# A change to a kernel

A Trainium2 kernel in raw Bass. Each change is traced through the code before it is run; then its result is given, and at the end why.

## The inputs

The reference program's inputs, by name, type and shape:

~~~text
x: float32 [8, 256, 128]
ctx_1024: float32 [8, 256, 128]
mask_BxS_ik0: int32 [8, 256]
mask_Bx1x1xS2_ff0: float32 [8, 1, 1, 256]
L0_ffn_W1: float32 [512, 128]
L0_ffn_b1: float32 [512]
L0_ffn_W2: float32 [128, 512]
L0_ffn_b2: float32 [128]
L1_xattn_Wq: float32 [128, 1024]
L1_xattn_Wkv: float32 [128, 2048]
L1_xattn_Wout: float32 [1024, 128]
L1_xattn_bout: float32 [128]
L1_ffn_bn_gamma: float32 [128]
L1_ffn_bn_beta: float32 [128]
L1_ffn_w_q: float32 [2048, 128]
L1_ffn_keys_p: float32 [8, 32, 2, 128]
L1_ffn_down: float32 [8192, 128]
L1_ffn_up: float32 [8192, 128]
L2_xattn_Wq: float32 [128, 128]
L2_xattn_bq: float32 [128]
L2_xattn_Wk: float32 [128, 128]
L2_xattn_bk: float32 [128]
L2_xattn_Wv: float32 [128, 128]
L2_xattn_bv: float32 [128]
L2_xattn_Wo: float32 [128, 128]
L2_xattn_bo: float32 [128]
L2_ffn_w_red: float32 [128, 16]
L2_ffn_wg: float32 [8, 16]
L2_ffn_W1: float32 [8, 128, 256]
L2_ffn_b1: float32 [8, 256]
L2_ffn_W2: float32 [8, 256, 128]
L2_ffn_b2: float32 [8, 128]
L3_xattn_Wq: float32 [128, 1024]
L3_xattn_Wk: float32 [128, 1024]
L3_xattn_Wv: float32 [128, 1024]
L3_xattn_Wo: float32 [1024, 128]
L3_ffn_gate_w: float32 [8, 128]
L3_ffn_we_gate: float32 [8, 128, 128]
L3_ffn_we_up: float32 [8, 128, 128]
L3_ffn_we_down: float32 [8, 128, 128]
L3_ffn_ws_gate: float32 [256, 128]
L3_ffn_ws_up: float32 [256, 128]
L3_ffn_ws_down: float32 [128, 256]
~~~

## The kernel

This version passes the check below. Parts that the changes do not touch are left out, as marked.

~~~python
from contextlib import ExitStack
import concourse.bass as bass
from concourse import mybir
from concourse.alu_op_type import AluOpType as ALU
ACT = mybir.ActivationFunctionType
AX = mybir.AxisListType.X
F32 = mybir.dt.float32
BF16 = mybir.dt.bfloat16
I32 = mybir.dt.int32
U32 = mybir.dt.uint32
P = 128
D = 128
BATCH, SEQ = 8, 256
TOKENS = BATCH * SEQ
TILES = TOKENS // P
# ... lines 16 to 21 stand in the diff
EPS = 1e-5
PENALTY = 1.0e6
RSQRT_SEED = float(0x5F3759DF)
NEWTON = 3
LN_CHAIN = 4 * NEWTON
WIDE_LOADS = {"rows": 5, "keys": 4}
LAYERS = ["raw", "ffn0", "rows", "ffn1", "bias", "ffn2", "keys", "ffn3"]
def take_counts(layer, c):
    layer.ctx, layer.xn, layer.ln, layer.stat, layer.stages = c["ctx"], c["xn"], c["ln"], c["stat"], c["stages"]
class Wide:
    def __init__(self, kind, base, number):
        self.kind, self.wide, self.number = kind, True, number
        take_counts(self, base)
        self.pairs = number * BATCH * PAIRS
        self.batches, self.values = number * BATCH, number * BATCH * 4
        self.after = dict(base, ctx=base["ctx"] + BATCH, xn=base["xn"] + TPB * BATCH, ln=base["ln"] + BATCH,
                          stat=base["stat"] + 7 * BATCH, stages=base["stages"] + 1)
class Narrow:
    def __init__(self, kind, base, number):
        self.kind, self.wide, self.number = kind, False, number
        take_counts(self, base)
        self.after = dict(base, ctx=base["ctx"] + (BATCH if kind == "raw" else 0), xn=base["xn"] + TPB * BATCH, ln=base["ln"] + BATCH,
                          stat=base["stat"] + 7 * BATCH, stages=base["stages"] + 1)
# ... lines 45 to 48 left out
def known_below(g, n):
    return isinstance(g, int) and g < n
def build(nc, w, out, layers):
    with ExitStack() as ctx:
        def sb(name, shape, dt=F32):
            return ctx.enter_context(nc.sbuf_tensor("sb_" + name, shape, dt))
        def sem(name):
            return ctx.enter_context(nc.semaphore(name))
# ... lines 57 to 70 left out
        scratch = sb("scratch", [P, 2])
# ... lines 72 to 77 left out
        QT = sb("QT", [P, PAIRS, SEQ])
        KM = sb("KM", [P, PAIRS, 2, SEQ])
        VP = sb("VP", [P, TPB, HEADS, P])
        both = sb("both", [P, 4096])
        OT = sb("OT", [P, PAIRS, SEQ])
# ... lines 83 to 86 left out
        QA, OTN = OT[:, 0:4, :], OT[:, 4:8, :].rearrange("p a b -> p (a b)")
# ... lines 88 to 92 left out
        halves = xnT_all[:].rearrange("p (a n) -> p a n", a=2)
        ctxN = XO[:, 0:SEQ].rearrange("p (i d) -> p i d", i=TPB)
        heads_all = xn_all
        slabmask, oneat, notat = sb("slabmask", [P, 4]), sb("oneat", [P, 2]), sb("notat", [P, 2])
        ninv = sb("ninv", [P, 2, 4, 4])
        QK = KM
        PRW = both[:].rearrange("p (g h i k) -> p g h i k", g=4, h=2, i=TPB)
# ... lines 100 to 105 stand in the diff
        rowpen = sb("rowpen", [P, TILES])
        keymask = xn_all[:].rearrange("p a b -> p (a b)")
        W1ALL = sb("W1ALL", [P, 4096])
        WQ1, WK1, WV1 = (W1ALL[:, 1024 * i:1024 * i + 1024] for i in range(3))
        WO1 = W1ALL[:, 3072:4096].rearrange("p (j d) -> p j d", j=PAIRS)
        ctx_all = W1ALL[:, 0:TOKENS]
        values_all = W1ALL[:, TOKENS:2 * TOKENS].rearrange("p (t d) -> p t d", t=TILES)
        WQ3, WK3, WV3 = (sb(n, [P, 1024]) for n in ("WQ3", "WK3", "WV3"))
        WO3 = sb("WO3", [P, PAIRS, D])
# ... lines 115 to 118 left out
        psum = ctx.enter_context(nc.psum_tensor("bank", [P, 8 * GROUP], F32))
        bank = [psum[:, i * GROUP:(i + 1) * GROUP] for i in range(8)]
# ... lines 121 to 131 left out
        stage_done = sem("stage_done")
        stat_step = sem("stat_step")
        seed_ready = sem("seed_ready")
        newton_step = sem("newton_step")
        xn_ready = sem("xn_ready")
        ctx_ready = sem("ctx_ready")
        n_ln, n_xnT, n_kq, n_kq_out, n_vq = sem("n_ln"), sem("n_xnT"), sem("n_kq"), sem("n_kq_out"), sem("n_vq")
        n_km, n_ka, n_xa, n_vp, n_masks = sem("n_km"), sem("n_ka"), sem("n_xa"), sem("n_vp"), sem("n_masks")
        n_s, n_max, n_t, n_qa, n_st = sem("n_s"), sem("n_max"), sem("n_t"), sem("n_qa"), sem("n_st")
        n_exp, n_av, n_ot, n_back = sem("n_exp"), sem("n_av"), sem("n_ot"), sem("n_back")
# ... lines 142 to 148 stand in the diff
        w_qk, w_qk_out, w_v, w_v_out = sem("w_qk"), sem("w_qk_out"), sem("w_v"), sem("w_v_out")
        w_ln, w_ln_out, w_out, w_added = sem("w_ln"), sem("w_ln_out"), sem("w_out"), sem("w_added")
        biased = sem("biased")
        def own_wait(dve, cell=0):
            dve.memset(scratch[:, cell:cell + 1], 0.0)
        def seed(dve, variance, lo, hi, at):
            dve.tensor_scalar(veps[:, lo:hi], variance, EPS, None, ALU.add).then_inc(stat_step, 1)
            dve.tensor_scalar(vhalf[:, lo:hi], variance, EPS, -0.5, ALU.add, ALU.mult).then_inc(stat_step, 1)
# ... lines 157 to 160 left out
            dve.tensor_scalar(rstd[:, lo:hi].bitcast(I32), vbits[:, lo:hi], -1.0, RSQRT_SEED,
                              ALU.mult, ALU.add).then_inc(seed_ready, 1)
        S = dict(
            x=x, xn_all=xn_all, xnT_all=xnT_all, ident=ident, identB=identB, bank=bank, psum=psum, outT=outT, QT=QT, OT=OT,
            both=both, KM=KM, VP=VP, stats=stats, mv=mv, veps=veps, vbits=vbits, rstd=rstd,
            onesB=onesB, w_in=w_in, const_in=const_in, stat_step=stat_step,
            seed_ready=seed_ready, newton_step=newton_step, xn_ready=xn_ready, stage_done=stage_done,
            setup_done=setup_done, seed=seed, own_wait=own_wait)
        zero = {k: 0 for k in ("ctx", "xn", "ln", "stat", "stages")}
        kinds = LAYERS
        plan, now = [], zero
        for kind in kinds[:layers]:
            if kind.startswith("ffn"):
                plan.append(FeedForward(kind, now))
            elif kind in ("rows", "keys"):
# ... lines 176 to 180 left out
        for A in plan:
# ... lines 182 to 192 left out
        def _(sp):
# ... lines 194 to 210 left out
            for A in layers_attn:
                more = A is not layers_attn[-1]
                if A.kind == "keys":
                    sp.wait_ge(ffn.lnT_done, 3 * GROUPS)
                    sp.dma_start(keymask, w["keymask"].broadcast_to([P, TOKENS])).then_inc(keymask_in, 16)
                if A.kind == "bias":
                    sp.wait_ge(stage_done, A.stages - 1)
                    sp.dma_start(ctx_all, ctxT_v).then_inc(ctx_all_in, 16)
                    continue
                with sp.Fori(0, BATCH - 1) as b:
                    sp.wait_ge(ctx_ready, A.ctx + b + 1)
                    sp.dma_start(ctxT_in[:], ctxT_v[:, bass.ts(b + 1, SEQ)]).then_inc(ctx_in, 16)
# ... lines 223 to 237 left out
            for kind, pairs in layer_weights:
                sp.wait_ge(w_in[layer_of[kind]], 16 * (len(pairs) or ffn.n_loads(kind)))
# ... lines 240 to 243 left out
            if plan[-1].kind == "ffn3":
                for g in range(GROUPS):
                    sp.wait_ge(ffn.added[3], g + 2)
                    tiles = slice(TPG * g, TPG * g + TPG)
                    sp.dma_start(out[:, tiles, :], x[:, tiles, :]).then_inc(out_done, 16)
                sp.wait_ge(out_done, 16 * GROUPS)
            else:
                sp.wait_ge(stage_done, len(plan))
# ... lines 252 to 263 left out
        def narrow_tensor(pe, A):
# ... lines 265 to 300 left out
            def out_product(b, where):
                for i in range(TPB):
                    last = pe.matmul(where[:, i * D:(i + 1) * D], XO[:, SEQ + i * P:SEQ + (i + 1) * P], WO[:],
                                     start=True, stop=True)
                last.then_inc(n_out, 1)
            def scores(n, k):
# ... lines 307 to 321 left out
                for r in range(4):
                    rows = slice(32 * r, 32 * r + 32)
# ... lines 324 to 344 left out
            def turned_scores(b, k):
                if k == 0:
# ... lines 347 to 353 left out
                    for half_ in range(2):
                        for r in range(4):
                            rows = slice(32 * r, 32 * r + 32)
# ... lines 357 to 359 left out
                else:
                    pe.wait_ge(n_exp, 3 * A.g(b) + k)
                    half_ = k - 1
                    for r in range(4):
                        rows = slice(32 * r, 32 * r + 32)
# ... lines 365 to 371 left out
            def weighted(b, half_):
                pe.wait_ge(n_exp, 3 * A.g(b) + 2 + half_)
                if half_ == 0:
                    pe.wait_ge(n_vp, A.g(b) + 1)
                    if b + 1 < BATCH:
                        pe.wait_ge(n_half, 3 * A.g(b + 1) + 3)
                    if b >= 1:
                        pe.wait_ge(n_ot, 2 * A.g(b - 1) + 2)
                    if biased_kind and 2 <= b < BATCH - 1:
                        pe.wait_ge(n_added, b - 1)
                whole, rest = narrow_slot(b, 1 + half_), narrow_slot(b, 0)
                for s in range(2):
                    slab = 2 * half_ + s
                    for r in range(4):
                        pe.matmul(bank[half_][32 * r:32 * r + 32, s * SEQ:(s + 1) * SEQ], VPN[:, b % 2, 0, slab, r, :],
                                  whole[:, r, s * SEQ:(s + 1) * SEQ], start=True, stop=False)
                    for r in range(4):
                        last = pe.matmul(bank[half_][32 * r:32 * r + 32, s * SEQ:s * SEQ + P],
                                         VPN[:, b % 2, 1, slab, r, :], rest[:, r, slab * P:(slab + 1) * P],
                                         start=False, stop=True)
                last.then_inc(n_av, 1)
# ... lines 393 to 403 left out
            if A.stages:
                pe.wait_ge(stage_done, A.stages)
# ... lines 406 to 451 left out
        def narrow_scalar(act, A):
            biased_kind = A.kind == "bias"
            def norm_out(m):
                act.wait_ge(n_ln, A.lns(m))
                if biased_kind:
# ... lines 457 to 461 left out
                    act.activation(XO[:, 0:width], bank[2][:, 0:width], ACT.Copy).then_inc(n_xnT, 1)
                else:
                    if m >= 2:
                        act.wait_ge(n_s, 3 * A.g(m - 2) + 3)
                    act.activation(QTN[:, m % 2, :], bank[2][:, 0:SEQ], ACT.Copy).then_inc(n_xnT, 1)
            def ahead_of_all():
# ... lines 468 to 472 left out
                for n, home in enumerate(AHEAD):
                    act.wait_ge(pre_done, 4 + n + 1)
                    act.activation(values_all[:, TPG * n:TPG * n + TPG, :],
                                   bank[home][:].rearrange("p (t d) -> p t d", t=TPG), ACT.Copy).then_inc(pre_out, 1)
            def queries(m):
# ... lines 478 to 480 left out
                act.activation(QTN[:, m % 2, :], bank[3][:, 0:SEQ], ACT.Identity, bias=bq2[:]).then_inc(n_kq_out, 1)
            def copy_half(n, k):
# ... lines 483 to 486 left out
                act.activation(halves[:, at % 2, :], psum[:, 2 * GROUP:4 * GROUP], ACT.Copy).then_inc(n_copied, 1)
            def queries_out(b):
                for half_ in range(2):
# ... lines 490 to 492 left out
                    act.activation(QA[:, 2 * half_:2 * half_ + 2, :],
                                   bank[4 + half_][:].rearrange("p (s n) -> p s n", s=2), ACT.Copy).then_inc(n_qa, 1)
            def exps(b, k):
                act.wait_ge(n_st, 3 * A.g(b) + k + 1)
                user = b - 2 if k == 0 else b - 1
                if user >= 0:
                    act.wait_ge(n_av, 2 * A.g(user) + 2)
                act.activation(narrow_slot(b, k), score_banks(4), ACT.Exp, scale=8 ** -0.5).then_inc(n_exp, 1)
            def heads_out(b, half_):
                act.wait_ge(n_av, 2 * A.g(b) + half_ + 1)
                if b >= 1:
                    act.wait_ge(n_back, 2 * A.g(b - 1) + half_ + 1)
                act.activation(OTN[:, half_ * GROUP:(half_ + 1) * GROUP], bank[half_][:], ACT.Copy).then_inc(n_ot, 1)
            if biased_kind:
                ahead_of_all()
            if A.stages:
                act.wait_ge(stage_done, A.stages)
# ... lines 510 to 530 left out
            if biased_kind:
                for back in range(BATCH - 3, BATCH):
                    act.wait_ge(n_ln, A.lns(BATCH + back - (BATCH - 3)))
                    act.wait_ge(n_out, back)
                    act.activation(XO[:, SEQ:2 * SEQ], bank[2 + back % 2][:, SEQ:2 * SEQ], ACT.Copy).then_inc(n_xnT, 1)
        def narrow_vector(dve, A, following):
            biased_kind = A.kind == "bias"
            def normalise(m):
                dve.wait_ge(newton_step, LN_CHAIN * (A.ln + m + 1))
# ... lines 540 to 543 left out
                for i in range(TPB):
                    dve.tensor_scalar(xn[:, i, :], x[:, TPB * m + i, :], mv[:, i, 0:1], rstd[:, i:i + 1],
                                      ALU.subtract, ALU.mult).then_inc(xn_ready, 1)
# ... lines 547 to 559 left out
            def add_out(b, where):
                dve.wait_ge(n_out, b + 1)
                dve.wait_ge(n_biased, b + 1)
                xb = x[:, TPB * b:TPB * b + TPB, :]
                dve.tensor_tensor(xb, where[:, 0:SEQ].rearrange("p (i d) -> p i d", i=TPB), xb, ALU.add)\
                   .then_inc(n_added, 1)
            def maxima(n, k):
                at = 3 * A.g(n) + k
                dve.wait_ge(n_s, at + 1)
                if k == 0 and n >= 2:
                    dve.wait_ge(n_t, 2 * A.g(n - 2) + 2)
                reduce_half(n, k, 0, psum[:, 0:2 * GROUP]).then_inc(n_half, 1)
                dve.wait_ge(n_copied, at + 1)
                reduce_half(n, k, 2, halves[:, at % 2, :]).then_inc(n_max, 1)
            def reduce_half(n, k, r, src):
                i = 1 if k < 2 else 0
                flat = XA[:, n % 2, i].rearrange("p s d -> p (s d)")
                if k < 2:
                    first, dims = 2 * k * D + (0 if k else 16) + 32 * r, [[32, 2], [D, 2]]
                    src = src.rearrange("p (r s n) -> p r s n", r=2, s=2)
                else:
                    first, dims = 16 + 32 * r, [[32, 2], [2 * D - 16, 2], [D, 2]]
# ... lines 582 to 597 left out
            if not A.stages:
# ... lines 599 to 606 left out
                dve.tensor_scalar(notat[:], oneat[:], -1.0, 1.0, ALU.mult, ALU.add).then_inc(n_masks, 1)
# ... lines 608 to 650 left out
            dve.nop().then_inc(stage_done, 1)
        def narrow_pool(pool, A):
# ... lines 653 to 695 left out
            def bias_residual(m):
                pool.wait_ge(xn_ready, A.xn + TPB * m + TPB)
                xb = x[:, TPB * m:TPB * m + TPB, :]
                pool.tensor_tensor(xb, xb, bo2[:].unsqueeze(1).broadcast_to([P, TPB, D]), ALU.add).then_inc(n_biased, 1)
            def add_heads(b):
                pool.wait_ge(n_fin, 2 * A.g(b) + 2)
                xb = x[:, TPB * b:TPB * b + TPB, :]
                pool.tensor_tensor(xb, xb, heads_all[:, TPB * b:TPB * b + TPB, :], ALU.add).then_inc(n_added0, 1)
# ... lines 704 to 708 left out
            rsqrt(pool, 0, TPB, A.ln)
            if not A.stages:
# ... lines 711 to 719 left out
            for b in narrow_steps():
                m = b + 2
                if m < BATCH:
                    rsqrt(pool, 0, TPB, A.ln + m)
# ... lines 724 to 727 left out
                    key_forms(m)
                    own_values(m)
                if b >= 0 and not biased_kind:
                    add_heads(b)
        def clear(pool, A):
            pool.memset(VP[:], 0.0).then_inc(zeros_done, 1)
# ... lines 734 to 758 stand in the diff
            def queries_keys(b, j):
                g = pair(b, j)
                if not known_below(g, 1):
                    pe.wait_ge(w_qk_out, g)
                if j == 0:
                    pe.wait_ge(ctx_ready, A.ctx + b + 1)
                    pe.wait_ge(w_ln_out, A.batches + b + 1)
# ... lines 766 to 783 stand in the diff
                        last = pe.matmul(bank[5][:, i * D:(i + 1) * D], OT[:, j, i * P:(i + 1) * P], WO[:, j, :],
                                         start=(j == 0), stop=(j == PAIRS - 1))
# ... lines 786 to 793 stand in the diff
                        rows = slice(64 * h, 64 * h + 64)
                        last = pe.matmul(s[:, h, i, :], QK[rows, t, 0, i * P:(i + 1) * P], QK[rows, t, 1, :],
                                         start=True, stop=True)
                last.then_inc(w_scores, 1)
            def transposes(b, t):
                g = pair(b, t)
                for i in range(TPB):
# ... lines 801 to 807 stand in the diff
                            n = h * TPB + kt
# ... lines 809 to 857 stand in the diff
            norm(0)
            queries_keys(0, 0)
            values(0, 0, None)
# ... lines 861 to 890 stand in the diff
                    act.wait_ge(w_av, g - 1)
# ... lines 892 to 926 stand in the diff
                    dve.tensor_scalar(xn[:, i, :], x[:, TPB * b + i, :], mv[:, i, 0:1], rstd[:, i:i + 1],
                                      ALU.subtract, ALU.mult).then_inc(xn_ready, 1)
            def norm_out(b):
                dve.wait_ge(w_ln, A.batches + b + 1)
# ... lines 931 to 939 stand in the diff
            def add_out(b):
                dve.wait_ge(w_out, A.batches + b + 1)
                if A.kind == "rows":
                    dve.wait_ge(biased, b + 1)
                xb = x[:, bass.ds(TPB * b, TPB), :]
                dve.tensor_tensor(xb, bank[5][:, 0:SEQ].rearrange("p (i d) -> p i d", i=TPB), xb, ALU.add)\
                   .then_inc(w_added, 1)
# ... lines 947 to 960 stand in the diff
                dve.reciprocal(winv[:, t % 4], wsum[:, t % 4]).then_inc(w_inv, 1)
            def copy_pt(b, t):
                g = pair(b, t)
                if not known_below(g, 2):
                    dve.wait_ge(w_av, g - 1)
# ... lines 966 to 993 stand in the diff
                dve.tensor_scalar(rowpen[:], rowmask[:], -1.0, PENALTY, ALU.add, ALU.mult).then_inc(rowpen_ready, 1)
                dve.wait_ge(rowpen_ready, 1)
# ... lines 996 to 1006 stand in the diff
                ffn.early_stats(dve, following)
            add_out(last_b)
# ... lines 1009 to 1024 stand in the diff
                        .then_inc(biased, 1)
            rsqrt(pool, 0, TPB, A.ln)
            if A.kind == "rows":
                pool.wait_ge(w_in[layer_of[A.kind]], 16 * WIDE_LOADS[A.kind])
            wide_parts(pool, step)
        @block.tensor
        def _(pe):
            for A in plan:
                if isinstance(A, Wide):
                    wide_tensor(pe, A)
                elif isinstance(A, Narrow):
# ... lines 1036 to 1039 left out
        def _(act):
            for A in plan:
                if isinstance(A, Wide):
                    wide_scalar(act, A)
                elif isinstance(A, Narrow):
# ... lines 1045 to 1074 left out
        def rsqrt(pool, lo, hi, ln, rounds=range(NEWTON)):
            step = LN_CHAIN * ln
            if 0 in rounds:
                pool.wait_ge(seed_ready, ln + 1)
            y, a = rstd[:, lo:hi], ntmp[:, lo:hi]
            for k in rounds:
                if k:
                    pool.wait_ge(newton_step, step + 4 * k)
                pool.tensor_tensor(a, y, y, ALU.mult).then_inc(newton_step, 1)
                pool.wait_ge(newton_step, step + 4 * k + 1)
                pool.tensor_tensor(a, a, vhalf[:, lo:hi], ALU.mult).then_inc(newton_step, 1)
                pool.wait_ge(newton_step, step + 4 * k + 2)
                pool.tensor_tensor(a, a, c15[:, lo:hi], ALU.add).then_inc(newton_step, 1)
                pool.wait_ge(newton_step, step + 4 * k + 3)
                pool.tensor_tensor(y, y, a, ALU.mult).then_inc(newton_step, 1)
        def ready_next(pool, A):
            if A.wide:
                wq = weights[A.kind][0]
                pool.wait_ge(w_in[layer_of[A.kind]], 16 * WIDE_LOADS[A.kind])
                pool.tensor_scalar(wq[:], wq[:], 64 ** -0.5, 1.0, ALU.mult, ALU.mult).then_inc(wq_ready, 1)
# ... lines 1095 to 1105 left out
class FeedForward:
    def __init__(self, kind, base):
        self.kind = kind
# ... lines 1109 to 1111 left out
        self.after = dict(base, xn=base["xn"] + TILES, ln=base["ln"] + norms,
                          stat=base["stat"] + 2 * TILES + 6 + (GROUPS + 4 if norms == 3 else 0),
                          stages=base["stages"] + 1)
# ... lines 1115 to 1122 left out
def feed_forward(nc, ctx, sb, sem, S, w):
    x, xn_all, xnT_all, ident, identB = (S[n] for n in ("x", "xn_all", "xnT_all", "ident", "identB"))
    bank, outT, QT, OT, both, KM, VP = (S[n] for n in ("bank", "outT", "QT", "OT", "both", "KM", "VP"))
# ... lines 1126 to 1128 left out
    stage_done, setup_done = S["stage_done"], S["setup_done"]
# ... lines 1130 to 1163 left out
    before = sb("before", [P, P], BF16)
# ... lines 1165 to 1235 left out
    def norm_vector(dve, A):
        tile_stats(dve, EARLY, TILES, A.stat + 2 * EARLY + 3)
        for n, (lo, hi) in enumerate(((0, EARLY), (EARLY, TILES))):
            dve.wait_ge(newton_step, LN_CHAIN * (A.ln + n + 1))
            for i in range(lo, hi):
                dve.tensor_scalar(xn_all[:, i, :], x[:, i, :], mv[:, i, 0:1], rstd[:, i:i + 1],
                                  ALU.subtract, ALU.mult).then_inc(xn_ready, 1)
# ... lines 1243 to 1248 left out
    def norm_scalar(act, A):
        for g in range(GROUPS):
            act.wait_ge(lnT_done, GROUPS * A.index + g + 1)
            act.activation(xnT_all[:, g * GROUP:(g + 1) * GROUP], bank[g][:], ACT.Copy).then_inc(xnT_ready, 1)
# ... lines 1253 to 1258 left out
    def add_vector(dve, A, g, home):
# ... lines 1260 to 1263 left out
        dve.tensor_tensor(xg, home[:].rearrange("p (i d) -> p i d", i=TPG), xg, ALU.add).then_inc(added[A.index], 1)
# ... lines 1265 to 1301 left out
    def scalar0(act, A):
        weights_in(act, A)
        act.activation(absjunk, W1T[:], ACT.Abs, accum_out=abssum[:, 0:1]).then_inc(abs_ready, 1)
        act.wait_ge(abs_ready, 1)
        act.activation(absjunk, W2T[:], ACT.Abs, accum_out=abssum[:, 1:2]).then_inc(abs_ready, 1)
        norm_scalar(act, A)
        def body(g):
            for s in range(4):
# ... lines 1310 to 1312 left out
                act.activation(hidden[:, s, :], bank[s][:], ACT.Gelu, bias=b1c[:, s:s + 1]).then_inc(act_ready[0], 1)
# ... lines 1314 to 1316 left out
            act.activation(outT[:], bank[4][:], ACT.Identity, bias=b2c[:]).then_inc(outT_ready[0], 1)
        groups(act, body)
    def vector0(dve, A, before_last):
        def ternary():
# ... lines 1321 to 1324 left out
            dve.tensor_scalar(neghalf[:], half[:], -0.5, None, ALU.mult).then_inc(scale_ready, 1)
            dve.wait_ge(scale_ready, 2)
            dve.tensor_scalar(half[:], half[:], 0.5, None, ALU.mult).then_inc(scale_ready, 1)
            dve.wait_ge(scale_ready, 3)
            for n, wt in enumerate((W1T, W2T)):
# ... lines 1330 to 1336 left out
                dve.tensor_tensor(wt[:], wt[:], below, ALU.add).then_inc(tern_step, 1)
# ... lines 1338 to 1357 left out
    def tensor1(pe, A):
# ... lines 1359 to 1382 left out
        def step(first, last_, i, t):
# ... lines 1384 to 1418 left out
    def scalar1(act, A):
        weights_in(act, A)
        act.wait_ge(ak_done, 1)
        act.activation(AK, bank[4][:], ACT.Copy).then_inc(ak_ready, 1)
# ... lines 1423 to 1430 left out
        def copy_sims(first, i, t):
# ... lines 1432 to 1435 left out
            act.activation(sims[:, t % 4, :], bank[6][:], ACT.Copy).then_inc(sims_ready, 1)
# ... lines 1437 to 1443 left out
        def step(first, last_, i, t):
            for h in range(PK_HEADS):
                n = PK_HEADS * i + h
                act.wait_ge(sum_ready, n + 1)
                if first > 0 or h >= 2:
                    act.wait_ge(gated_ready, n - 1)
                act.activation(sig_bank(h), pairsum[:, h % 4, :], ACT.Sigmoid).then_inc(sig_ready, 1)
                if h == 1 and last_ > 2:
                    inputs(first + 3, i + 3, t + 3)
                if h == 4 and last_ > 1:
                    copy_sims(first + 2, i + 2, t + 2)
                if h == 6 and last_ > 0:
                    lowered(first + 1, i + 1, t + 1)
# ... lines 1457 to 1463 left out
    def pool1(pool, A):
        def step(first, last_, i, t):
            pool.wait_ge(sims_ready, i + 1)
            s = sims[:, t % 4, :].rearrange("p (h q k) -> p h q k", h=PK_HEADS, q=2)
            for h in range(PK_HEADS):
                if first > 0 or h >= 4:
                    pool.wait_ge(gated_ready, PK_HEADS * i + h - 3)
                dst = pairsum[:, h % 4, :].rearrange("p (i j) -> p i j", i=NK)
                pool.tensor_tensor(dst, s[:, h, 0, :].unsqueeze(2).broadcast_to([P, NK, NK]),
                                   s[:, h, 1, :].unsqueeze(1).broadcast_to([P, NK, NK]), ALU.add)\
                    .then_inc(sum_ready, 1)
        steps1(pool, step)
    def vector1(dve, A, before_last):
# ... lines 1477 to 1486 left out
        dve.wait_ge(newton_step, LN_CHAIN * (A.ln + 3))
        weights_in(dve, A)
        dve.tensor_tensor(bn_a[:], rstd[:, 0:1], gamma[:], ALU.mult).then_inc(bn_step, 1)
        dve.wait_ge(bn_step, 1)
        dve.tensor_tensor(bn_c[:], bnmv[:, 0:1], bn_a[:], ALU.mult).then_inc(bn_step, 1)
# ... lines 1492 to 1499 left out
        def combine(i, t):
            dve.wait_ge(top_done, 16 * i + 16)
            pair = top[:, t % 2].rearrange("p (h q) k -> p h q k", q=2)
# ... lines 1503 to 1513 left out
        def mix(i, t):
            dve.wait_ge(wT_done, PK_HEADS * i + PK_HEADS)
            dve.wait_ge(act_ready[1], 2 * i + 2)
            for half_ in range(2):
                hg = HG[:, t % 2, 4 * half_:4 * half_ + 4, :]
                wt = bank[4 + half_][:].rearrange("p (c n) -> p c n", c=4)
                dve.tensor_tensor(hg, wt, hg, ALU.mult).then_inc(mixed, 1)
        def add_tile(i):
            dve.wait_ge(back_done[1], i + 1)
            xi = x[:, bass.ds(i, 1), :].rearrange("p a d -> p (a d)")
            dve.tensor_tensor(xi, bank[7][:, 0:D], xi, ALU.add).then_inc(added[1], 1)
        def step(first, last_, i, t):
            dve.wait_ge(best_done, PK_HEADS * i + PK_HEADS)
            for h in range(PK_HEADS):
                n = PK_HEADS * i + h
                dve.wait_ge(sig_ready, n + 1)
                if first > 0 or h >= 4:
                    dve.wait_ge(wT_done, n - 3)
                dve.scalar_tensor_tensor(out=gated[:, h % 4, :], in0=pairsum[:, h % 4, :],
                                         scalar=best[:, t % 2, h, TOPK - 1:TOPK], in1=sig_bank(h),
                                         op0=ALU.is_ge, op1=ALU.mult).then_inc(gated_ready, 1)
                if h == 0 and first > 0:
                    mix(i - 1, t - 1)
                if h == 4:
                    if first > 0:
                        add_tile(i - 1)
                    if last_ > 0:
                        tops(i + 1, t + 1, 0, 16)
                        combine(i + 1, t + 1)
                if h == 5 and last_ > 0:
                    bests(i + 1, t + 1, 0, 4)
                if h == 6 and last_ > 0:
                    bests(i + 1, t + 1, 4, 8)
# ... lines 1547 to 1586 left out
    def shared_act(act, q):
# ... lines 1588 to 1592 left out
        act.activation(shared_u[:, q % 4, :], bank[2 * u + 1][:], ACT.Copy).then_inc(sh_act, 1)
    def shared_evac(act, g):
        act.wait_ge(sh_down, g + 1)
        act.activation(shared_out[:, g, :], bank[4 + g % 2][:], ACT.Copy).then_inc(sh_out, 1)
    def pool3(pool, A):
# ... lines 1598 to 1603 left out
        def add(g):
# ... lines 1605 to 1638 left out
    def gate_exp(act, A):
        act.wait_ge(gexp_go, A.index - 1)
        act.activation(gt["e8"][:], gt["t1"][:], ACT.Exp).then_inc(gexp_done, 1)
    def gate_out(act, A, first):
        k = A.index - 2
        for half_ in range(2):
# ... lines 1645 to 1647 left out
    def gate_vector(dve, A):
# ... lines 1649 to 1674 left out
        if k == 1:
            link(dve.tensor_tensor(oh2[:], wide(gt["idxf"][:, :, 1]), iota, ALU.is_equal))
            dve.tensor_tensor(picks[:], oh1[:], oh2[:], ALU.add).then_inc(count_done, 1)
# ... lines 1678 to 1945 left out
def lay_out(np, ml_dtypes, **i):
# ... lines 1947 to 1959 left out
    a = dict(
# ... lines 1961 to 1964 left out
        keymask=c(i["mask_Bx1x1xS2_ff0"].reshape(1, TOKENS)),
# ... lines 1966 to 1983 left out
        before=(np.arange(P)[:, None] < np.arange(P)[None, :]).astype(bf),
# ... lines 1985 to 1992 left out
~~~

## The check

Each version is built for the chip and then run in the instruction-level simulator with its race detector on. The run must end, and the outputs must be finite and agree with the reference within bounds. A version can fail by a data race, a semaphore race, a deadlock, NaN or inf, wrong values, a read of memory that it has not written, or a refusal by the build. The simulator fills memory that was never written with NaN and refuses most reads of bytes that still belong to an earlier tile.

## Change 1, to the kernel above

~~~diff
--- before.py
+++ after.py
@@ -16,6 +16,8 @@
 TPB = SEQ // P
 HEADS = 16
 PAIRS = HEADS // 2
+STEPS = PAIRS // 2
+BIG = 3.0e38
 GROUP = 512
 GROUPS = TOKENS // GROUP
 TPG = GROUP // P
@@ -100,6 +102,7 @@
         PTW = QT[:].rearrange("p a b -> p (a b)").rearrange("p (g h i q) -> p g h i q", g=2, h=2, i=TPB)
         VW = VP[:].rearrange("p a b c -> p (a b c)")[:, 0:2048].rearrange("p (i n) -> p i n", i=TPB)
         wneg, wsum, winv = (sb(n, [P, 4, 2, TPB]) for n in ("wneg", "wsum", "winv"))
+        pen = sb("pen", [P, SEQ])
         outT = sb("outT", [P, GROUP])
         QTN = outT[:].rearrange("p (b n) -> p b n", b=2)
         rowmask = sb("rowmask", [P, TILES], I32)
@@ -142,7 +145,8 @@
         n_inv, n_fin, n_out = sem("n_inv"), sem("n_fin"), sem("n_out")
         n_biased, n_added, n_added0 = sem("n_biased"), sem("n_added"), sem("n_added0")
         wq_ready = sem("wq_ready")
-        w_scores, w_masked, w_neg, w_exp = sem("w_scores"), sem("w_masked"), sem("w_neg"), sem("w_exp")
+        w_scores, w_pen, w_neg, w_exp = sem("w_scores"), sem("w_pen"), sem("w_neg"), sem("w_exp")
+        w_turn = sem("w_turn")
         w_inv, w_norm, w_turned = sem("w_inv"), sem("w_norm"), sem("w_turned")
         w_pt = [sem("w_pt0"), sem("w_pt1")]
         w_av, w_ot = sem("w_av"), sem("w_ot")
@@ -734,25 +738,27 @@
             pool.wait_ge(zeros_done, A.zeros - 1)
             pool.memset(VPN[:].rearrange("p b t s r c -> p (b t s r) c")[:, :, 8:9], 1.0).then_inc(zeros_done, 1)
         def wide_parts(eng, step):
-            for t in range(PAIRS):
-                step("first", 0, t)
+            for u in range(STEPS):
+                step("first", 0, u)
             with eng.Fori(1, BATCH - 1) as b:
-                for t in range(PAIRS):
-                    step("loop", b, t)
-            for t in range(PAIRS):
-                step("last", BATCH - 1, t)
-        def back_by(b, t, n):
-            return (b, t - n) if t >= n else (b - 1, t - n + PAIRS)
+                for u in range(STEPS):
+                    step("loop", b, u)
+            for u in range(STEPS):
+                step("last", BATCH - 1, u)
+        def steps_back(b, u, n):
+            return (b, u - n) if u >= n else (b - 1, u - n + STEPS)
         def wide_scores(t):
             return psum[:, (t % 2) * 2 * GROUP:(t % 2 + 1) * 2 * GROUP].rearrange("p (h i k) -> p h i k", h=2, i=TPB)
         def wide_tensor(pe, A):
             WQ, WK, WV, WO = weights[A.kind]
             def pair(b, t):
                 return A.pairs + PAIRS * b + t
+            def heads(b, u):
+                return A.pairs // 2 + STEPS * b + u
             def norm(b):
                 pe.wait_ge(xn_ready, A.xn + TPB * b + TPB)
                 if not known_below(b, 1):
-                    pe.wait_ge(w_ot, A.pairs + PAIRS * b - 5)
+                    pe.wait_ge(w_v_out, A.values + 4 * b)
                 for i in range(TPB):
                     last = pe.transpose(bank[6][:, i * P:(i + 1) * P], xn[:, i, :], ident[:])
                 last.then_inc(w_ln, 1)
@@ -766,18 +772,18 @@
                 pe.matmul(bank[7][:, 0:SEQ], WQ[:, j * P:(j + 1) * P], xnT[:], start=True, stop=True)
                 pe.matmul(bank[7][:, SEQ:2 * SEQ], WK[:, j * P:(j + 1) * P], ctxT[:],
                           start=True, stop=True).then_inc(w_qk, 1)
-            def values(b, u, weighted_so_far):
-                half_, kt = u // 2, u % 2
-                if weighted_so_far is not None:
-                    pe.wait_ge(w_ot, A.pairs + weighted_so_far)
-                elif u == 0:
+            def values(b, v, heads_so_far):
+                half_, kt = v // 2, v % 2
+                if heads_so_far is not None:
+                    pe.wait_ge(w_ot, heads_so_far)
+                elif v == 0:
                     pe.wait_ge(w_ln_out, A.batches + b + 1)
                 else:
-                    pe.wait_ge(w_v_out, A.values + 4 * b + u)
+                    pe.wait_ge(w_v_out, A.values + 4 * b + v)
                 pe.matmul(bank[6][:], ctxT[:, kt * P:(kt + 1) * P], WV[:, half_ * GROUP:(half_ + 1) * GROUP],
                           start=True, stop=True).then_inc(w_v, 1)
             def out_product(b, turned):
-                pe.wait_ge(w_ot, A.pairs + PAIRS * (b + 1))
+                pe.wait_ge(w_ot, heads(b + 1, 0))
                 pe.wait_ge(w_pt[1], A.pairs + turned)
                 for i in range(TPB):
                     for j in range(PAIRS):
@@ -786,8 +792,9 @@
                 last.then_inc(w_out, 1)
             def scores(b, t):
                 g = pair(b, t)
+                pe.wait_ge(w_qk_out, g + 1)
                 if not known_below(g, 2):
-                    pe.wait_ge(w_exp, g - 1)
+                    pe.wait_ge(w_neg, 4 * g - 4)
                 s = wide_scores(t)
                 for i in range(TPB):
                     for h in range(2):
@@ -801,7 +808,7 @@
                     pe.wait_ge(w_norm, 2 * g + i + 1)
                     if not known_below(g, 1):
                         pe.wait_ge(w_pt[i], g)
-                    if t == 1 and i == 1 and not known_below(b, 1):
+                    if t == 2 and i == 1 and not known_below(b, 1):
                         pe.wait_ge(w_added, A.batches + b)
                     for h in range(2):
                         for kt in range(TPB):
@@ -809,49 +816,56 @@
                             last = pe.transpose(bank[4 + i][:, n * P:(n + 1) * P],
                                                 PRW[:, t % 4, h, i, kt * P:(kt + 1) * P], ident[:])
                     last.then_inc(w_turned, 1)
-            def weighted(b, t):
-                g = pair(b, t)
+            def weighted(b, u):
                 for i in range(TPB):
-                    pe.wait_ge(w_pt[i], g + 1)
-                if not known_below(g, 1):
-                    pe.wait_ge(w_ot, g)
-                if t in (0, 4):
-                    pe.wait_ge(w_v_out, A.values + 4 * b + (2 if t == 0 else 4))
-                elif t in (1, 2):
-                    pe.wait_ge(w_v_out, A.values + 4 * b + t + 2)
-                elif t in (3, 5, 6) and not (isinstance(b, int) and b == BATCH - 1):
-                    if t == 3:
+                    pe.wait_ge(w_pt[i], pair(b, 2 * u + 2))
+                if not known_below(heads(b, u), 1):
+                    pe.wait_ge(w_ot, heads(b, u))
+                if u == 0:
+                    pe.wait_ge(w_v_out, A.values + 4 * b + 3)
+                else:
+                    pe.wait_ge(w_v_out, A.values + 4 * b + 4)
+                if not (isinstance(b, int) and b == BATCH - 1):
+                    if u == 1:
                         pe.wait_ge(w_ln_out, A.batches + b + 2)
-                    else:
-                        pe.wait_ge(w_v_out, A.values + 4 * b + t)
-                for kt in range(TPB):
-                    for h in range(2):
-                        rows = slice(64 * h, 64 * h + 64)
-                        last = pe.matmul(bank[6][rows, 0:SEQ], VW[:, kt, (2 * t + h) * 64:(2 * t + h + 1) * 64],
-                                         PTW[:, t % 2, h, kt, :], start=kt == 0, stop=kt == TPB - 1)
-                last.then_inc(w_av, 1)
-            def step(part, b, t):
+                    elif u >= 2:
+                        pe.wait_ge(w_v_out, A.values + 4 * b + 3 + u)
+                for t in (2 * u, 2 * u + 1):
+                    for kt in range(TPB):
+                        for h in range(2):
+                            rows = slice(64 * h, 64 * h + 64)
+                            last = pe.matmul(bank[6][rows, (t % 2) * SEQ:(t % 2 + 1) * SEQ],
+                                             VW[:, kt, (2 * t + h) * 64:(2 * t + h + 1) * 64],
+                                             PTW[:, t % 2, h, kt, :], start=kt == 0, stop=kt == TPB - 1)
+                    last.then_inc(w_av, 1)
+            def step(part, b, u):
                 more, behind = part != "last", part != "first"
-                scores(b, t)
-                if t == 3 and behind:
-                    out_product(b - 1, PAIRS * b + 1)
-                if t < 6:
-                    queries_keys(b, t + 2)
+                for t in (2 * u, 2 * u + 1):
+                    scores(b, t)
+                if behind or u >= 2:
+                    weighted(*steps_back(b, u, 2))
+                heads_so_far = heads(b, u - 1) if behind or u >= 2 else None
+                if u < 3:
+                    queries_keys(b, 2 * u + 2)
                 elif more:
-                    queries_keys(b + 1, t - 6)
-                if behind or t >= 3:
-                    weighted(*back_by(b, t, 3))
-                if behind or t >= 2:
-                    transposes(*back_by(b, t, 2))
-                weighted_so_far = PAIRS * b + t - 2 if behind or t >= 3 else None
-                if t == 0:
-                    values(b, 1, weighted_so_far)
-                if t in (3, 4):
-                    values(b, t - 1, weighted_so_far)
-                if t == 5 and more:
+                    queries_keys(b + 1, 0)
+                if behind or u >= 1:
+                    bt, ut = steps_back(b, u, 1)
+                    transposes(bt, 2 * ut)
+                if u < 3:
+                    values(b, u + 1, heads_so_far)
+                elif more:
+                    values(b + 1, 0, heads_so_far)
+                if u < 3:
+                    queries_keys(b, 2 * u + 3)
+                elif more:
+                    queries_keys(b + 1, 1)
+                if behind or u >= 1:
+                    transposes(bt, 2 * ut + 1)
+                if u == 2 and more:
                     norm(b + 1)
-                if t == 7 and more:
-                    values(b + 1, 0, weighted_so_far)
+                if u == 1 and behind:
+                    out_product(b - 1, PAIRS * b + 2)
             pe.wait_ge(stage_done, A.stages)
             pe.wait_ge(w_in[layer_of[A.kind]], 16 * WIDE_LOADS[A.kind])
             pe.wait_ge(wq_ready, A.number + 1)
@@ -861,30 +875,30 @@
             queries_keys(0, 1)
             wide_parts(pe, step)
             last_b = BATCH - 1
-            weighted(last_b, 5)
+            weighted(last_b, 2)
             transposes(last_b, 6)
-            weighted(last_b, 6)
             transposes(last_b, 7)
-            weighted(last_b, 7)
+            weighted(last_b, 3)
             out_product(last_b, PAIRS * BATCH)
         def wide_scalar(act, A):
+            def pair(b, t):
+                return A.pairs + PAIRS * b + t
+            def heads(b, u):
+                return A.pairs // 2 + STEPS * b + u
             def queries_keys(b, j):
                 act.wait_ge(w_qk, pair(b, j) + 1)
                 act.activation(QK[:, j, :, :], bank[7][:].rearrange("p (a n) -> p a n", a=2), ACT.Copy)\
                    .then_inc(w_qk_out, 1)
-            def pair(b, t):
-                return A.pairs + PAIRS * b + t
-            def exps(b, t):
+            def exps(b, t, tiles):
                 g = pair(b, t)
-                act.wait_ge(w_neg, g + 1)
-                if not known_below(g, 4):
-                    act.wait_ge(w_turned, 2 * (g - 3))
-                s = wide_scores(t)
-                for i in range(TPB):
+                for i in tiles:
                     for h in range(2):
-                        last = act.activation(PRW[:, t % 4, h, i, :], s[:, h, i, :], ACT.Exp,
-                                              bias=wneg[:, t % 4, h, i:i + 1], accum_out=wsum[:, t % 4, h, i:i + 1])
-                last.then_inc(w_exp, 1)
+                        act.wait_ge(w_neg, 4 * g + 2 * i + h + 1)
+                        p = PRW[:, t % 4, h, i, :]
+                        last = act.activation(p, p, ACT.Exp, scale=-1.0, bias=wneg[:, t % 4, h, i:i + 1],
+                                              accum_out=wsum[:, t % 4, h, i:i + 1])
+                if tiles[-1] == TPB - 1:
+                    last.then_inc(w_exp, 1)
             def copy_pt(b, t):
                 g = pair(b, t)
                 if not known_below(g, 2):
@@ -892,35 +906,44 @@
                 act.wait_ge(w_turned, 2 * g + 2)
                 act.activation(PTW[:, t % 2, :, :, P:2 * P], bank[5][:].rearrange("p (h i q) -> p h i q", h=2, i=TPB),
                                ACT.Copy).then_inc(w_pt[1], 1)
-            def heads_out(b, t):
-                act.wait_ge(w_av, pair(b, t) + 1)
-                if t == 0 and not known_below(b, 1):
+            def heads_out(b, u):
+                act.wait_ge(w_av, pair(b, 2 * u + 2))
+                if u == 0 and not known_below(b, 1):
                     act.wait_ge(w_out, A.batches + b)
-                act.activation(OT[:, t, :], bank[6][:, 0:SEQ], ACT.Copy).then_inc(w_ot, 1)
-            def step(part, b, t):
+                act.activation(OT[:, 2 * u:2 * u + 2, :], bank[6][:].rearrange("p (t q) -> p t q", t=2), ACT.Copy)\
+                   .then_inc(w_ot, 1)
+            def step(part, b, u):
                 more, behind = part != "last", part != "first"
-                if t < 6:
-                    queries_keys(b, t + 2)
+                exps(b, 2 * u, (0, 1))
+                exps(b, 2 * u + 1, (0,))
+                if behind or u >= 2:
+                    heads_out(*steps_back(b, u, 2))
+                exps(b, 2 * u + 1, (1,))
+                if behind or u >= 1:
+                    bt, ut = steps_back(b, u, 1)
+                    copy_pt(bt, 2 * ut)
+                if u < 3:
+                    queries_keys(b, 2 * u + 3)
                 elif more:
-                    queries_keys(b + 1, t - 6)
-                if behind or t >= 3:
-                    heads_out(*back_by(b, t, 3))
-                if behind or t >= 2:
-                    copy_pt(*back_by(b, t, 2))
-                exps(b, t)
+                    queries_keys(b + 1, 1)
+                if behind or u >= 1:
+                    copy_pt(bt, 2 * ut + 1)
             act.wait_ge(stage_done, A.stages)
-            queries_keys(0, 0)
             queries_keys(0, 1)
             wide_parts(act, step)
             last_b = BATCH - 1
-            heads_out(last_b, 5)
+            heads_out(last_b, 2)
             copy_pt(last_b, 6)
-            heads_out(last_b, 6)
             copy_pt(last_b, 7)
-            heads_out(last_b, 7)
+            heads_out(last_b, 3)
         def wide_vector(dve, A, following):
             def pair(b, t):
                 return A.pairs + PAIRS * b + t
+            def penalty(b):
+                if A.kind == "rows":
+                    dve.tensor_copy(pen[:, 0:TPB], rowpen[:, bass.ds(TPB * b, TPB)]).then_inc(w_pen, 1)
+                else:
+                    dve.tensor_copy(pen[:], keymask[:, bass.ds(b * SEQ, SEQ)]).then_inc(w_pen, 1)
             def normalise(b):
                 dve.wait_ge(newton_step, LN_CHAIN * (A.ln + b + 1))
                 for i in range(TPB):
@@ -931,9 +954,12 @@
                 if not known_below(b, 1):
                     dve.wait_ge(w_qk, A.pairs + PAIRS * b)
                 dve.tensor_copy(xnT[:], bank[6][:, 0:SEQ]).then_inc(w_ln_out, 1)
-            def values(b, u):
-                half_, kt = u // 2, u % 2
-                dve.wait_ge(w_v, A.values + 4 * b + u + 1)
+            def queries_keys(b, j):
+                dve.wait_ge(w_qk, pair(b, j) + 1)
+                dve.tensor_copy(QK[:, j, :, :], bank[7][:].rearrange("p (a n) -> p a n", a=2)).then_inc(w_qk_out, 1)
+            def values(b, v):
+                half_, kt = v // 2, v % 2
+                dve.wait_ge(w_v, A.values + 4 * b + v + 1)
                 if not known_below(b, 1):
                     dve.wait_ge(w_av, A.pairs + PAIRS * (b - 1) + (4 if half_ == 0 else PAIRS))
                 dve.tensor_copy(VW[:, kt, half_ * GROUP:(half_ + 1) * GROUP], bank[6][:]).then_inc(w_v_out, 1)
@@ -947,14 +973,18 @@
             def maxima(b, t):
                 g = pair(b, t)
                 s = wide_scores(t)
-                if A.kind == "rows":
-                    mask = rowpen[:, bass.ds(TPB * b, TPB)].unsqueeze(1).unsqueeze(3).broadcast_to([P, 2, TPB, SEQ])
-                else:
-                    mask = keymask[:, bass.ds(b * SEQ, SEQ)].unsqueeze(1).unsqueeze(1).broadcast_to([P, 2, TPB, SEQ])
+                dve.wait_ge(w_pen, A.batches + b + 1)
                 dve.wait_ge(w_scores, g + 1)
-                dve.tensor_tensor(s, s, mask, ALU.add).then_inc(w_masked, 1)
-                dve.wait_ge(w_masked, g + 1)
-                dve.tensor_reduce(wneg[:, t % 4], s, AX, ALU.max, negate=True).then_inc(w_neg, 1)
+                if not known_below(g, 4):
+                    dve.wait_ge(w_turned, 2 * (g - 3))
+                if not known_below(g, 1):
+                    dve.wait_ge(w_turn, g)
+                dve.memset(scratch[:, 1:2], 0.0).then_inc(w_turn, 1)
+                for i in range(TPB):
+                    mask = pen[:, i:i + 1].broadcast_to([P, SEQ]) if A.kind == "rows" else pen[:]
+                    for h in range(2):
+                        dve.tensor_tensor_reduce(PRW[:, t % 4, h, i, :], s[:, h, i, :], mask, -1.0, BIG, ALU.add,
+                                                 ALU.min, wneg[:, t % 4, h, i:i + 1]).then_inc(w_neg, 1)
             def inverses(b, t):
                 g = pair(b, t)
                 dve.wait_ge(w_exp, g + 1)
@@ -966,28 +996,36 @@
                 dve.wait_ge(w_turned, 2 * g + 1)
                 dve.tensor_copy(PTW[:, t % 2, :, :, 0:P], bank[4][:].rearrange("p (h i q) -> p h i q", h=2, i=TPB))\
                    .then_inc(w_pt[0], 1)
-            def step(part, b, t):
+            def step(part, b, u):
                 more, behind = part != "last", part != "first"
-                if behind or t >= 1:
-                    inverses(*back_by(b, t, 1))
-                maxima(b, t)
-                if t == 0 and more:
+                maxima(b, 2 * u)
+                maxima(b, 2 * u + 1)
+                inverses(b, 2 * u)
+                if u < 3:
+                    queries_keys(b, 2 * u + 2)
+                elif more:
+                    queries_keys(b + 1, 0)
+                if u == 0 and more:
                     norm_stats(dve, A, b + 1)
-                if t == 4 and more:
+                inverses(b, 2 * u + 1)
+                if u == 3 and more:
+                    penalty(b + 1)
+                if behind or u >= 1:
+                    bt, ut = steps_back(b, u, 1)
+                    copy_pt(bt, 2 * ut)
+                if u < 3:
+                    values(b, u + 1)
+                elif more:
+                    values(b + 1, 0)
+                if u == 2 and more:
                     normalise(b + 1)
-                if t == 3 and behind:
-                    add_out(b - 1)
-                if behind or t >= 2:
-                    copy_pt(*back_by(b, t, 2))
-                if t == 0:
-                    values(b, 1)
-                if t in (3, 4):
-                    values(b, t - 1)
-                if t == 5 and more:
+                if behind or u >= 1:
+                    copy_pt(bt, 2 * ut + 1)
+                if u == 2 and more:
                     norm_out(b + 1)
                     take_context(dve, A, b + 1)
-                if t == 7 and more:
-                    values(b + 1, 0)
+                if u == 1 and behind:
+                    add_out(b - 1)
             normalise(0)
             if A.kind == "rows":
                 dve.wait_ge(rowmask_in, 16)
@@ -996,11 +1034,12 @@
                 dve.wait_ge(w_in[layer_of[A.kind]], 16 * WIDE_LOADS[A.kind])
             else:
                 dve.wait_ge(keymask_in, 16)
+            penalty(0)
             norm_out(0)
+            queries_keys(0, 0)
             values(0, 0)
             wide_parts(dve, step)
             last_b = BATCH - 1
-            inverses(last_b, 7)
             copy_pt(last_b, 6)
             copy_pt(last_b, 7)
             if following:
@@ -1009,16 +1048,18 @@
             dve.wait_ge(w_added, A.batches + BATCH)
             dve.nop().then_inc(stage_done, 1)
         def wide_pool(pool, A):
-            def step(part, b, t):
-                g = A.pairs + PAIRS * b + t
-                pool.wait_ge(w_inv, g + 1)
-                for i in range(TPB):
-                    p = PRW[:, t % 4, :, i, :]
-                    pool.tensor_tensor(p, p, winv[:, t % 4, :, i:i + 1].broadcast_to([P, 2, SEQ]),
-                                       ALU.mult).then_inc(w_norm, 1)
-                if t < NEWTON and part != "last":
-                    rsqrt(pool, 0, TPB, A.ln + b + 1, [t])
-                if t == 3 and A.kind == "rows":
+            def step(part, b, u):
+                for t in (2 * u, 2 * u + 1):
+                    pool.wait_ge(w_inv, A.pairs + PAIRS * b + t + 1)
+                    for i in range(TPB):
+                        p = PRW[:, t % 4, :, i, :]
+                        pool.tensor_tensor(p, p, winv[:, t % 4, :, i:i + 1].broadcast_to([P, 2, SEQ]),
+                                           ALU.mult).then_inc(w_norm, 1)
+                if u == 0 and part != "last":
+                    rsqrt(pool, 0, TPB, A.ln + b + 1, [0, 1])
+                if u == 1 and part != "last":
+                    rsqrt(pool, 0, TPB, A.ln + b + 1, [2])
+                if u == 1 and A.kind == "rows":
                     pool.wait_ge(xn_ready, A.xn + TPB * b + TPB)
                     xb = x[:, bass.ds(TPB * b, TPB), :]
                     pool.tensor_tensor(xb, xb, bo1[:].unsqueeze(1).broadcast_to([P, TPB, D]), ALU.add)\
~~~

### Trace

1. The diff, in order:
 - Adds `STEPS = 4`, `BIG`, `pen` [128, 256] F32 and semaphores `w_pen`, `w_turn`. `w_masked` goes.
 - `wide_parts` runs four steps of two pairs. `steps_back` replaces `back_by`.
 - PE: the waits of `norm`, `values`, `out_product`, `scores`, `transposes` and `weighted` change. Banks 0-3 hold scores, 4-5 turned weights (5 also the out product), 6 norm/values/heads, 7 q/k.
 - ACT: `exps` works in place on `PRW`, `heads_out` moves two pairs, and odd q/k copies remain.
 - DVE: adds `penalty` and even q/k copies. `maxima` becomes `tensor_tensor_reduce` from PSUM into `PRW`, with `wneg` as accumulator. The step is reordered.
 - Pool: two pairs per step, with Newton rounds [0,1] and then [2].

2. `wide_parts` and counters. `heads(b,u) = A.pairs // 2 + 4b + u`. One layer gives 8*4 = 32 `w_ot` increments, and `A.pairs` is 0 or 64, so the base is 0 or 32. `w_neg` gains 4 per pair, and `w_pen` gains 1 per batch against `A.batches + b + 1`. `w_turn` gains 1 per pair against `g`. All carry into layer "keys".

3. Arithmetic of the new softmax. The stored value is p = -(s + mask), and `wneg` = min(BIG, p) = -max(s + mask). `exps` computes exp(-1.0*p + wneg) = exp(s + mask - max), the former quantity. `tensor_tensor_reduce` reads one PSUM tensor (`s`) and one SBUF tensor (`mask`) and writes SBUF, so the limit of one PSUM tensor input, given in the Trainium skill (PSUM page), is kept. The positional order (scale, initial value, op0, op1, accumulator) is coherent with these values. The builder's signature is not printed.

4. `pen`: can it be read before it is written, or overwritten early? `penalty(0)` follows `rowpen_ready` or `keymask_in`, and `maxima` has `dve.wait_ge(w_pen, A.batches + b + 1)`. `penalty(b + 1)` comes at u=3 after `inverses(b, 7)`. That waits `w_exp` of pair 7, raised only after ACT met `w_neg` 4g+4, so every reader of `pen` is complete. The rows kind uses columns 0-1 only, the ones written.

5. `PRW` slot t%4. Writer for pair g: `maxima`, after `w_turned >= 2*(g-3)`, both transposes of g-4. Those followed `w_norm`, hence `w_inv` and `w_exp`, so old `wsum`, `winv` and `wneg` uses are over too. ACT then waits `4 * g + 2 * i + h + 1` for each quarter and overwrites in place. Pool waits `w_inv`, PE waits `w_norm`. With `tiles=(0,)` no increment is attached, and with `(1,)` it is. ACT is strict FIFO, so the earlier half is before it.

6. Score banks. `scores` for g waits `w_neg >= 4g-4`, meaning pair g-2 is fully reduced. That pair used the same banks, and ACT no longer reads PSUM scores. g=2 waits 4 and g=3 waits 8, both exact.

7. `w_qk_out` now has two incrementing engines. Can a wait be met by the wrong one? PE order is j = 0,1 | 2,3 | 4,5 | 6,7 | next 0,1. DVE takes 0, 2u+2 and next 0, while ACT takes 1, 2u+3 and next 1. The matmul for g waits `w_qk_out >= g`, so the copy of g cannot start until the copy of g-1 has incremented. Increments are strictly chained. `scores` waits g+1, which the copy of g itself supplies. QK slot 0 of the next batch is written after `w_qk` from a matmul behind scores(b,7), and matmuls complete in program order by the tensor engine page. Closed.

8. Bank 6, middle batch b. Step 0: weighted(b-1,2), then values(b,1). Step 1: weighted(b-1,3), values(b,2). Step 2: weighted(b,0), values(b,3), norm(b+1). Step 3: weighted(b,1), values(b+1,0).
 - weighted(b-1,2) follows values(b,0): wait 4(b-1)+3+2 = 4b+1. Good.
 - weighted(b-1,3) follows values(b,1): 4b+2. Good.
 - weighted(b,0) follows values(b,2): 4b+3. Good.
 - norm(b+1) waits 4b+4. weighted(b,1) waits `w_ln_out` b+2.
 - each values after a weighted waits `heads(b,u-1)`, the count after heads (b,u-2). Good.
 First batch: values(0,1) and (0,2) wait 1 and 2. Last batch: weighted(7,1) follows values(7,3), wait 4b+4, and weighted 2 and 3 are guarded by `w_ot`.

9. Two groups in bank 6: the second t uses `start=True` in the same quadrants. It clears bits, not data, and the first t's columns are already complete. `heads_out` waits `pair(b, 2u+2)`, both increments. Correct.

10. VW reuse. values(b+1,0) writes half 0 after `w_av` 8b+4, given by weighted(b,1) earlier in PE step 3. values(b,2) waits 8b, given by weighted(b-1,3) earlier in step 1. Neither blocks itself.

11. Bank 5 and OT. At step 1 PE runs transposes 8b and 8b+1, then `out_product(b - 1, PAIRS * b + 2)`, waiting for exactly those copies. The next bank 5 writer is transposes(b,2), i=1, which waits `w_added` b; hence `t == 2`. heads_out(b,0), at step 2, waits `w_out` b before overwriting OT. `heads(b+1,0)` demands all four copies of the batch. The last product waits 64 copies and 32 heads.

12. PTW slot: copy of g waits `w_av >= g-1`. For pair 2(u-1) copied in step u, pair 2(u-2) is weighted at the front of PE step u, before the transposes. Closed.

13. Deadlock walk, step u. PE scores need step u-1 results only. DVE does both maxima. ACT exps 2u and the first half of 2u+1, then heads_out(u-2) needs `weighted`, which PE has already reached. DVE inverses, then copies q/k 2u+2. PE transposes 2(u-1) using Pool output of step u-1, values waits ACT's heads_out, and q/k 2u+3 waits DVE's copy. DVE copy_pt and values follow in that order. At u=2 DVE `normalise(b + 1)` waits Newton: Pool ran rounds 0,1 after step 0, where `norm_stats` seeded, and round 2 after step 1. No cycle. PE `norm` waits DVE values(b,3) and `xn_ready`, both before DVE's `norm_out`.

14. xnT and ctxT. `norm_out(b+1)` waits `w_qk` 8(b+1). PE issues values(b,3) before q/k 7, so ctxT readers are done when `take_context` follows. Its body is left out.

15. `dve.memset(scratch[:, 1:2], 0.0)` repeats one address; `w_turn >= g` orders it after the previous one. Whether `own_wait` touches cell 1 inside `norm_stats` or `seed` is left out. Both writers would be on DVE, whose queue is strict FIFO.

16. Residual: Pool's bias at u=1 waits `xn_ready` for b, and `add_out(b)` in the next batch waits `biased`. Tail: `inverses(last_b, 7)` is removed but done inside step 3. `pen` adds 1 KiB, and the total cannot be formed from the printed lines.

17. Every reordered access closes. The riskiest is the `PRW` write by `maxima`, closed by `dve.wait_ge(w_turned, 2 * (g - 3))`. Next is the shared `w_qk_out`, closed by the matmul's `pe.wait_ge(w_qk_out, g)`. Remaining doubt lies in left-out uses of scratch cell 1, SBUF space and the reduce instruction's build checks. The forecast is a pass.

Verdict before the run: it passes the check (chance of passing: 80 in 100).

### Result

The version passed the check.

## Why change 1 passed

A near version failed with a data race:

~~~text
RaceCondition: Single-core race (core 0)
WRITE(sb_pen) without proper synchronization with prior op READ(sb_pen) which is DVE instruction #373, but this WRITE is only synchronized with DVE instructions through #359.
Prior Instruction I-9241 : DVE TENSOR_TENSOR_REDUCE_ADD_MIN out=[dt.float32@sb_both_set+3584:[[4096, 128], [1, 256]], dt.float32@sb_wneg_set+14:[[16, 128], [1, 1]]] in=[dt.float32@bank_set+1536:[[4096, 128], [1, 256]], dt.float32@sb_pen_set:[[256, 128], [0, 256]], 300000000000000000000000000000000000000, -1] isa_opcode=174 verify=True op_name=TENSOR_TENSOR_REDUCE_ADD_MIN rd1_en=True subdim=0 shape=CustomDveShape.TTSS imm2=0.0 row=1 perf_max=0 stateful=False 
[cut]
~~~

From that version to this one:

~~~diff
--- before.py
+++ after.py
@@ -147,4 +147,5 @@
         wq_ready = sem("wq_ready")
         w_scores, w_pen, w_neg, w_exp = sem("w_scores"), sem("w_pen"), sem("w_neg"), sem("w_exp")
+        w_turn = sem("w_turn")
         w_inv, w_norm, w_turned = sem("w_inv"), sem("w_norm"), sem("w_turned")
         w_pt = [sem("w_pt0"), sem("w_pt1")]
@@ -973,9 +974,11 @@
                 g = pair(b, t)
                 s = wide_scores(t)
-                dve.wait_ge(stage_done, A.stages)
                 dve.wait_ge(w_pen, A.batches + b + 1)
                 dve.wait_ge(w_scores, g + 1)
                 if not known_below(g, 4):
                     dve.wait_ge(w_turned, 2 * (g - 3))
+                if not known_below(g, 1):
+                    dve.wait_ge(w_turn, g)
+                dve.memset(scratch[:, 1:2], 0.0).then_inc(w_turn, 1)
                 for i in range(TPB):
                     mask = pen[:, i:i + 1].broadcast_to([P, SEQ]) if A.kind == "rows" else pen[:]
@@ -998,6 +1001,4 @@
                 maxima(b, 2 * u)
                 maxima(b, 2 * u + 1)
-                if u == 3 and more:
-                    penalty(b + 1)
                 inverses(b, 2 * u)
                 if u < 3:
@@ -1008,4 +1009,6 @@
                     norm_stats(dve, A, b + 1)
                 inverses(b, 2 * u + 1)
+                if u == 3 and more:
+                    penalty(b + 1)
                 if behind or u >= 1:
                     bt, ut = steps_back(b, u, 1)
~~~

The easiest place to break is `pen`, a single buffer that `penalty(b + 1)` overwrites while `maxima` of batch b may still be reading it on the same engine. In this version the copy stands after `inverses(b, 2 * u + 1)`. With u=3 that call runs `dve.wait_ge(w_exp, g + 1)` for pair 7. ACT raises `w_exp` only after `w_neg` reached 4g+4, one count for each of the pair's four reduces, so every read of `pen` has completed.

The near version called `penalty(b + 1)` directly after `maxima(b, 2 * u + 1)`, with no such wait between. Its message names `WRITE(sb_pen)` against a `TENSOR_TENSOR_REDUCE_ADD_MIN`, instruction #373, with ordering only through #359. The output `sb_both_set+3584` with `sb_wneg_set+14` decodes to slot 3, h=1, i=0. `bank_set+1536` and the stride-0 one-column mask fit an odd pair of "rows". That is likely pair 7's second reduce.

The deciding rule comes from the message: DVE queue order alone does not count as synchronization for the checker. The near version also lacks `w_turn` and its memset, and its `maxima` has an extra `dve.wait_ge(stage_done, A.stages)`. Its message does not concern these lines, and their separate effect is not run.

The trace in hindsight. Step 4 decided it: it put `penalty(b + 1)` after `inverses(b, 7)` and followed `w_exp` back to `w_neg` 4g+4, exactly the order that the near version lacks. No count or order in the steps is false, but step 15 falls back on the strict FIFO of the DVE queue, and the near version's message shows that the checker does not take that order alone as synchronization. The counts recheck: `w_turned` 2(g-3) covers pair g-4, `w_neg` 4g-4 covers pair g-2, the value waits are 4b+1, 4b+2 and 4b+3, and the tail waits are 64 and 32. Step 17 ranked `PRW` as the riskiest access and did not name `pen`, the one that failed in the near version; step 5 had closed `PRW` and step 4 had closed `pen`. Steps 14 and 15 rested partly on left-out bodies, step 16 on an unformed space total, and step 3 on an unprinted signature. The pass settles these doubts for the build and the simulator, not for the chip.

To carry over. When a single-buffered operand is refilled on the same engine that reads it, find a completion wait between the last read and the refill. A wait further down a chain through another engine suffices only if the refill is placed after it.
